# A change to a kernel

A Trainium2 kernel in Tile for eight cores. Each change is traced through the code before it is run; then its result is given, and at the end why.

## The inputs

From the reference program:

~~~python
kernel_name = 'mk_conv_seq_d2_conv_nchw384_ce5685'
~~~

The reference program's inputs, by name, type and shape, before any split over the cores:

~~~text
x: bfloat16 [4, 384, 48, 48]
L0_conv_conv_w: bfloat16 [384, 1, 7, 7]
L0_conv_bn_gamma: bfloat16 [384]
L0_conv_bn_beta: bfloat16 [384]
L0_conv_bn_mean: bfloat16 [384]
L0_conv_bn_var: bfloat16 [384]
L0_conv_ln_gamma: bfloat16 [384]
L0_conv_ln_beta: bfloat16 [384]
L0_conv_qkv_w: bfloat16 [1152, 384]
L0_conv_qkv_b: bfloat16 [1152]
L0_conv_proj_w: bfloat16 [384, 384]
L0_conv_proj_b: bfloat16 [384]
L1_conv_dw_w: bfloat16 [384, 1, 7, 7]
L1_conv_dw_b: bfloat16 [384]
L1_conv_ln_g: bfloat16 [384]
L1_conv_ln_b: bfloat16 [384]
L1_conv_w1: bfloat16 [384, 1536]
L1_conv_b1: bfloat16 [1536]
L1_conv_grn_g: bfloat16 [1536]
L1_conv_grn_b: bfloat16 [1536]
L1_conv_w2: bfloat16 [1536, 384]
L1_conv_b2: bfloat16 [384]
~~~

## The kernel

This version passes the check below.

~~~python
import ml_dtypes
import numpy as np
import concourse.bass as bass
import concourse.tile as tile
from concourse import mybir
from concourse.libnrt import PhysicalAddress, get_dma_mask_from_physical, logical_to_physical_core_id
from concourse.kernels.custom_comms.mesh import tile_mesh_allgather_device
F32 = mybir.dt.float32
BF = mybir.dt.bfloat16
I32 = mybir.dt.int32
AF = mybir.ActivationFunctionType
ALU = mybir.AluOpType
AX = mybir.AxisListType
ET = mybir.EngineType
GROUPS = [list(range(8))]
C, NT, NQ, HD, CH = 384, 2304, 1152, 48, 384
SCALE = HD ** -0.5
SAFE = 60.0
def input_shard_spec():
    return {"x": (("core_a", "core_b"), None, None, None)}
def _bf(a):
    return np.ascontiguousarray(np.asarray(a, dtype=np.float32).astype(ml_dtypes.bfloat16))
def _tables():
    ident = np.eye(128, dtype=np.float32)
    perm = np.zeros((128, 3, 512), np.float32)
    for c in range(C):
        h, d = divmod(c, HD)
        perm[c % 128, c // 128, h * 64 + d] = 1.0
    sel = np.zeros((128, 128), np.float32)
    sel[48, 0:64] = 1.0
    sel[112, 64:128] = 1.0
    m32 = np.zeros((128, 32), np.float32)
    for p in range(128):
        m32[p, p % 32] = 1.0
    blk = np.zeros((128, 32), np.float32)
    blk[0:48, 0::2] = 1.0
    blk[64:112, 1::2] = 1.0
    misc = np.concatenate([ident, sel, m32, blk], axis=1)
    edge = np.zeros((2, 128, 8), np.float32)
    for h in range(2):
        for p in range(128):
            s = p // 32
            for r in range(3):
                edge[h, p, r] = float(h) if r < 3 - s else 1.0
            for r in range(8, 12):
                edge[h, p, r - 5] = float(1 - h) if r >= 11 - s else 1.0
            edge[h, p, 7] = 1.0 if p in (48, 112) else 0.0
    pair = np.zeros((8, 128, 8), np.float32)
    for k in range(8):
        pair[k, :, k] = 1.0
        pair[k, :, k ^ 1] = 1.0
    return misc, perm, edge, pair
def kernel(tc, ins, outs):
    nc = tc.nc
    x = ins["x"]
    out = outs[0]
    misc_n, perm_n, edge_n, pair_n = _tables()
    misc_d = nc.inline_tensor(_bf(misc_n), name="misc_c")
    perm_d = nc.inline_tensor(_bf(perm_n), name="perm_c")
    edge_d = nc.inline_tensor(edge_n, name="edge_c")
    pair_d = nc.inline_tensor(pair_n, name="pair_c")
    zero_d = nc.inline_tensor(_bf(np.zeros((128, 3, 240))), name="zero_c")
    yland = [nc.dram_tensor(f"yland{i}", [8, C, CH], BF) for i in range(3)]
    x1d = nc.dram_tensor("x1d", [C, 32, 48], BF)
    pid = nc.partition_id()
    h = pid % 2
    partner = nc.s_assert_within(pid + 1 - 2 * h, 0, 7)
    def crow(j):
        return lin((2 - j) * 8, (2 * j - 2) * 8)
    def lin(a, b):
        return a + h * b if b > 0 else (a if b == 0 else (a + b) + (1 - h) * (-b))
    def gtok(j, dr):
        return lin((16 - 8 * j + dr) * 48, (8 + 16 * j) * 48)
    def ltok(j, dr):
        return lin((16 - 8 * j + dr) * 48, (16 * j - 16) * 48)
    with (
        tc.sbuf_pool(name="sb", bufs=1) as sb,
        tc.sbuf_pool(name="wk", bufs=2) as wk,
    ):
        cur = {}
        pro = tc.psum_pool(name="pp", bufs=7)
        cur["pool"], cur["bufs"] = pro.__enter__(), 7
        def psS():
            return cur["pool"].tile([128, 2, 512], F32, name="psS", bufs=2)
        def psO():
            return cur["pool"].tile([128, 2, 512], F32, name="psO", bufs=1)
        def psM(dt=F32, shape=(128, 512)):
            return cur["pool"].tile(list(shape), dt, name="psM", bufs=cur["bufs"])
        nc.scalar.preload_act_table_set("natural_log_exp_and_others")
        x_sb = sb.tile([128, 3, NQ], BF, name="x_sb")
        x_ot = sb.tile([128, 3, NQ], BF, name="x_ot", tag="x1")
        xr = x[0].rearrange("(t p) h w -> p t (h w)", p=128)
        xg = x[0].rearrange("(g c) h w -> c g (h w)", c=32)
        misc = sb.tile([128, 320], BF, name="misc")
        ident, sel, m32, blk = misc[:, 0:128], misc[:, 128:256], misc[:, 256:288], misc[:, 288:320]
        edge = sb.tile([128, 8], F32, name="edge")
        pairm = sb.tile([128, 8], F32, name="pairm")
        wqkp = sb.tile([128, 3, 3, 512], BF, name="wqkp", tag="tW")
        wqT, wkT, perm = wqkp[:, 0], wqkp[:, 1], wqkp[:, 2]
        qkvw = sb.tile([96, 12, C], BF, name="qkvw", tag="tB")
        pw = sb.tile([128, 3, C], BF, name="pw", tag="pw")
        EARLY = [("L0_conv_ln_gamma", 3), ("L0_conv_ln_beta", 3), ("L0_conv_bn_gamma", 3), ("L0_conv_bn_beta", 3),
                 ("L0_conv_bn_mean", 3), ("L0_conv_bn_var", 3), ("L0_conv_proj_b", 3)]
        LATE = [("L1_conv_dw_b", 3), ("L1_conv_ln_g", 3), ("L1_conv_ln_b", 3), ("L1_conv_b2", 3), ("L1_conv_b1", 12),
                ("L1_conv_grn_g", 12), ("L1_conv_grn_b", 12)]
        PCOL = {}
        n0 = 8
        for nm, k in EARLY:
            PCOL[nm] = n0
            n0 += k
        n1 = 0
        for nm, k in LATE:
            PCOL[nm] = 36 + n1
            n1 += k
        prow0 = sb.tile([n0, 128], BF, name="prow0")
        prow1 = sb.tile([n1, 128], BF, name="prow1")
        prm = sb.tile([128, 36 + n1], F32, name="prm")
        grnb = sb.tile([128, 12], BF, name="grnb")
        vbp = sb.tile([128, 4], BF, name="vbp")
        pb = sb.tile([128, 3], F32, name="pb")
        def load_row(eng, nm, k, t, r0):
            eng.dma_start(out=t[r0 : r0 + k, :], in_=ins[nm].rearrange("(t p) -> t p", p=128))
        nc.vector.memset(prow0[0:8, :], 0.0)
        v_sb = sb.tile([128, 18, 8, 64], BF, name="v_sb", tag="tV")
        pwT = sb.tile([128, 4, C], BF, name="pwT")
        ones = sb.tile([128, 128], BF, name="ones")
        nc.scalar.dma_start(out=misc[:], in_=misc_d[:, :])
        for j in range(3):
            nc.sync.dma_start(out=x_sb[:, :, j * CH : (j + 1) * CH], in_=xr[:, :, bass.ds(gtok(j, 0), CH)])
        def load_taps(w, name, eng):
            t = sb.tile([128, 12, 56], BF, name="taps", tag="taps")
            nc.vector.memset(t[:], 0.0)
            wf = w.rearrange("(g c) o kh kw -> c g (o kh kw)", c=32)
            for s in range(4):
                eng.dma_start(out=t[32 * s : 32 * s + 32, :, 0 : 49 - 7 * s], in_=wf[:, :, 7 * s : 49])
            return t
        taps0 = load_taps(ins["L0_conv_conv_w"], "taps0", nc.scalar)
        nc.scalar.dma_start(out=qkvw[:], in_=ins["L0_conv_qkv_w"].rearrange("(j o) c -> o j c", o=96))
        xsl = []
        def xs_tile():
            t = sb.tile([128, 12, 12, 48], BF, name="xs", tag="xs", bufs=2)
            return t
        def load_xs0(j, engs):
            t = xs_tile()
            for s in range(4):
                if not isinstance(engs, (list, tuple)):
                    engs = [engs] * 4
                eng = engs[s]
                dst = t[32 * s : 32 * s + 32].rearrange("c g h w -> c g (h w)")
                if j < 2:
                    eng.dma_start(out=dst, in_=xg[:, :, bass.ds(gtok(j, s - 3), 576)])
                else:
                    if s < 3:
                        eng.dma_start(out=dst[:, :, 0 : (3 - s) * 48], in_=xg[:, :, bass.ds(h * ((37 + s) * 48), (3 - s) * 48)])
                    eng.dma_start(out=dst[:, :, (3 - s) * 48 : (11 - s) * 48], in_=xg[:, :, bass.ds(h * (40 * 48), 384)])
                    eng.dma_start(out=dst[:, :, (11 - s) * 48 :], in_=xg[:, :, bass.ds(8 * 48 + h * (36 * 48), (s + 1) * 48)])
            return t
        nc.vector.memset(ones[:], 1.0)
        nc.vector.memset(wqkp[:, 0:2], 0.0)
        nc.vector.memset(v_sb[:], 0.0)
        nc.vector.memset(v_sb[:, :, :, 48:49], 1.0)
        nc.vector.memset(pwT[:], 0.0)
        xs00 = load_xs0(0, [nc.sync, nc.scalar, nc.sync, nc.scalar])
        nc.gpsimd.dma_start(out=x_ot[:], in_=xr[:, :, bass.ds((1 - h) * NQ, NQ)])
        nc.gpsimd.dma_start(out=perm, in_=perm_d[:, :, :])
        r0 = 8
        for nm, k in EARLY:
            load_row(nc.sync, nm, k, prow0, r0)
            r0 += k
        qb = ins["L0_conv_qkv_b"]
        for i in range(2):
            nc.sync.dma_start(
                out=prow0[4 * i : 4 * i + 4, :].rearrange("r (s z) -> r s z", s=2)[:, :, 0:48],
                in_=qb[768 * i : 768 * i + 384].rearrange("(r s d) -> r s d", s=2, d=48))
        nc.sync.dma_start(out=edge[:], in_=edge_d[bass.ds(h, 1), :, :].rearrange("a p f -> p (a f)"))
        xs01 = load_xs0(1, nc.sync)
        nc.sync.dma_start(out=pw[:], in_=ins["L0_conv_proj_w"].rearrange("(j o) c -> o j c", o=128))
        nc.sync.dma_start(out=pairm[:], in_=pair_d[bass.ds(pid, 1), :, :].rearrange("a p f -> p (a f)"))
        r0 = 0
        for nm, k in LATE:
            load_row(nc.sync, nm, k, prow1, r0)
            r0 += k
        taps1 = load_taps(ins["L1_conv_dw_w"], "taps1", nc.sync)
        x1v = x1d[:, :, :].rearrange("(t p) h w -> p t (h w)", p=128)
        x1g = x1d[:, :, :].rearrange("(g c) h w -> c g (h w)", c=32)
        nc.sync.dma_start(out=x1v[:, :, 0:144], in_=zero_d[:, :, 0:144])
        nc.sync.dma_start(out=x1v[:, :, 27 * 48 :], in_=zero_d[:, :, :])
        eps6 = sb.tile([128, 2], F32, name="eps6")
        nc.vector.memset(eps6[:, 0:1], 1e-6)
        nc.vector.memset(eps6[:, 1:2], 1e-5)
        def P(nm, j):
            return prm[:, PCOL[nm] + j : PCOL[nm] + j + 1]
        def diag_part(wd, taps, k, eng):
            src = taps[:].rearrange("p g (a k) -> p (g a) k", a=2)[:, :, 0:7]
            eng.tensor_tensor(
                wd[:, 6 * k : 6 * k + 6],
                src[:, 6 * k : 6 * k + 6].unsqueeze(3).to_broadcast([128, 6, 7, 32]),
                m32.unsqueeze(1).unsqueeze(1).to_broadcast([128, 6, 7, 32]),
                ALU.mult,
            )
        wd0 = sb.tile([128, 24, 7, 32], BF, name="wd0", tag="wd0")
        for k in range(4):
            diag_part(wd0, taps0, k, nc.vector)
        bn = sb.tile([128, 9], F32, name="bn")
        def params0():
            pt0 = psM(BF, (128, 128))
            nc.tensor.transpose(pt0[:, 0:n0], prow0[:], ident[0:n0, 0:n0])
            nc.vector.tensor_copy(prm[:, 0:n0], pt0[:, 0:n0])
            nc.vector.tensor_copy(vbp[:], prm[:, 4:8])
            c_g, c_b, c_m, c_v = (PCOL["L0_conv_bn_" + n] for n in ("gamma", "beta", "mean", "var"))
            nc.scalar.activation(bn[:, 6:9], prm[:, c_v : c_v + 3], AF.Ln, bias=eps6[:, 1:2])
            nc.scalar.activation(bn[:, 6:9], bn[:, 6:9], AF.Exp, scale=-0.5)
            nc.vector.tensor_mul(bn[:, 0:3], bn[:, 6:9], prm[:, c_g : c_g + 3])
            nc.vector.tensor_mul(bn[:, 6:9], bn[:, 0:3], prm[:, c_m : c_m + 3])
            nc.vector.tensor_sub(bn[:, 3:6], prm[:, c_b : c_b + 3], bn[:, 6:9])
        wvT = sb.tile([128, 3, C], BF, name="wvT")
        def wtrans():
            for t in range(3):
                for i, dst in enumerate((wkT, wqT, wvT)):
                    b0 = {0: 4, 1: 0, 2: 8}[i]
                    pt = psM(BF, (128, 4, 96))
                    for j in range(4):
                        nc.tensor.transpose(pt[:, j, :], qkvw[:, b0 + j, 128 * t : 128 * t + 128], ident[0:96, 0:96])
                    if i < 2:
                        o = dst[:, t, :].rearrange("p (h z) -> p h z", z=64)[:, :, 0:48]
                        nc.scalar.copy(o, pt[:].rearrange("p j (s d) -> p (j s) d", s=2))
                    else:
                        nc.scalar.copy(dst[:, t, :], pt[:].rearrange("p j o -> p (j o)"))
        def run(*micro):
            for m in micro:
                for _, f in m:
                    f()
        class LN:
            def __init__(self, src, dst, gname, bname, main):
                self.src, self.dst, self.g, self.b, self.main = src, dst, gname, bname, main
                self.n = CH
            def s1(self):
                def mm(t):
                    if t == 0:
                        self.mu_ps = psM()
                        if callable(self.src):
                            self.src = self.src()
                    nc.tensor.matmul(self.mu_ps[:, 0:CH], ones[:], self.src[:, t, :], start=(t == 0), stop=(t == 2))
                    if t == 2:
                        mu = wk.tile([128, CH], BF, name="mu")
                        if self.main:
                            nc.vector.tensor_scalar(mu[:], self.mu_ps[:, 0:CH], 1.0 / C, None, ALU.mult)
                        else:
                            nc.scalar.activation(mu[:], self.mu_ps[:, 0:CH], AF.Copy, scale=1.0 / C)
                        self.xc = wk.tile([128, 3, CH], BF, name="xc", bufs=3)
                        nc.vector.tensor_tensor(self.xc[:], self.src, mu[:].unsqueeze(1).to_broadcast([128, 3, CH]), ALU.subtract)
                        self.sq = wk.tile([128, 3, CH], BF, name="sq", bufs=2)
                        if self.main:
                            nc.vector.tensor_tensor(self.sq[:], self.xc[:], self.xc[:], ALU.mult)
                        else:
                            nc.scalar.activation(self.sq[:], self.xc[:], AF.Square)
                return [(200, lambda t=t: mm(t)) for t in range(3)]
            def s2(self):
                def mm(t):
                    if t == 0:
                        self.v_ps = psM()
                    nc.tensor.matmul(self.v_ps[:, 0:CH], ones[:], self.sq[:, t, :], start=(t == 0), stop=(t == 2))
                return [(200, lambda t=t: mm(t)) for t in range(3)]
            def s3(self):
                def f():
                    xc, dst = self.xc, self.dst
                    lnv = wk.tile([128, CH], F32, name="lnv", bufs=1)
                    nc.scalar.activation(lnv[:], self.v_ps[:, 0:CH], AF.Ln, bias=eps6[:, 0:1], scale=1.0 / C)
                    rstd = wk.tile([128, CH], BF, name="rstd")
                    nc.scalar.activation(rstd[:], lnv[:], AF.Exp, scale=-0.5)
                    nc.vector.tensor_tensor(xc[:], xc[:], rstd[:].unsqueeze(1).to_broadcast([128, 3, CH]), ALU.mult)
                    eng = nc.vector if self.main else nc.gpsimd
                    for t in range(3):
                        eng.tensor_scalar(dst[:, t, :], xc[:, t, :], P(self.g, t), P(self.b, t), ALU.mult, ALU.add)
                return [(0, f)]
        WAIT = [(200, None)]
        def ln_fill(l):
            return l.s1() + WAIT * 9 + l.s2() + WAIT * 5 + l.s3()
        ORDER = [(0, 3), (1, 3)] + [(a, d) for a in range(2) for d in (2, 4, 1, 5, 0, 6)]
        def conv_part(acc, xin, wd, t, idx):
            av = acc[:, 0:CH].rearrange("p (r w) -> p r w", w=48)
            for i in idx:
                a, d = ORDER[i]
                off = d - 3
                j0, j1 = max(0, -off), 48 - max(0, off)
                for g4 in range(4):
                    g = 4 * t + g4
                    nc.tensor.matmul(
                        av[32 * g4 : 32 * g4 + 32, :, j0:j1],
                        wd[:, 2 * g + a, d, :],
                        xin[:, g, 4 * a : 4 * a + 8, j0 + off : j1 + off],
                        start=(i == 0),
                        stop=(i == len(ORDER) - 1),
                        tile_position=(0, 32 * g4),
                        skip_group_check=True,
                    )
        WARM = 18
        xn = sb.tile([128, 3, NT], BF, name="xn", tag="tA")
        zn = sb.tile([128, 3, NQ], BF, name="zn", tag="tZ")
        q_sb = sb.tile([128, 4, NQ], BF, name="q_sb", tag="tQ")
        k_sb = sb.tile([128, 4, NT], BF, name="k_sb", tag="tK")
        attn = sb.tile([128, 4, NQ], BF, name="attn")
        def sl(c):
            return slice(c * CH, (c + 1) * CH)
        def conv(xin, wd, t, evac):
            box = {}
            def f(i):
                if i == 0:
                    box["acc"] = psM()
                conv_part(box["acc"], xin(), wd, t, (i,))
                if i == 13:
                    evac(box["acc"][:, 0:CH])
            return [(200, lambda i=i: f(i)) for i in range(14)]
        def conv0(xin, zc, t):
            return conv(xin, wd0, t, lambda acc: nc.vector.tensor_scalar(
                zc()[:, t, :], acc, bn[:, t : t + 1], bn[:, 3 + t : 4 + t], ALU.mult, ALU.add))
        def accum(mms, evac):
            box = {}
            def f(i):
                if i == 0:
                    box["acc"] = psM()
                a, b = mms[i]
                nc.tensor.matmul(box["acc"][:, 0:CH], a, b, start=(i == 0), stop=(i == len(mms) - 1))
                if i == len(mms) - 1:
                    evac(box["acc"][:, 0:CH])
            return [(200, lambda i=i: f(i)) for i in range(len(mms))]
        def kproj(r, c, act=False):
            def evac(acc):
                if act:
                    nc.scalar.activation(k_sb[:, r, sl(c)], acc, AF.Identity, bias=edge[:, 7:8])
                else:
                    nc.vector.tensor_scalar(k_sb[:, r, sl(c)], acc, edge[:, 7:8], None, ALU.add)
            return accum([(wkT[:, t, 128 * r : 128 * r + 128], xn[:, t, sl(c)]) for t in range(3)], evac)
        def qproj(r, q):
            ts = [t for t in range(3) if 96 * r < 128 * t + 128 and 96 * r + 96 > 128 * t]
            return accum(
                [(wqT[:, t, 128 * r : 128 * r + 128], xn[:, t, sl(q)]) for t in range(3)]
                + [(perm[:, t, 128 * r : 128 * r + 128], zn[:, t, sl(q)]) for t in ts],
                lambda acc: nc.vector.tensor_scalar(q_sb[:, r, sl(q)], acc, prm[:, r : r + 1], None, ALU.add))
        def vproj(kt):
            return accum(
                [(xn[:, t, 128 * kt : 128 * kt + 128], wvT[:, t, :]) for t in range(3)],
                lambda acc: nc.vector.tensor_copy(v_sb[:, kt, :, 0:48], acc.rearrange("p (h d) -> p h d", d=48)))
        lns = []
        for c in range(6):
            src = x_sb if c < 3 else x_ot
            lns.append(LN(src[:, :, sl(c % 3)], xn[:, :, sl(c)], "L0_conv_ln_gamma", "L0_conv_ln_beta", False))
        NV = 4
        zc0 = wk.tile([128, 3, CH], BF, name="zc")
        lz = LN(zc0[:], zn[:, :, sl(0)], "L0_conv_ln_gamma", "L0_conv_ln_beta", False)
        cv = [conv0(lambda: xs00, lambda: zc0, t) for t in range(3)]
        L = lns
        def kp(c):
            return kproj(0, c, act=True)
        def vp(*ks):
            for k in ks:
                run(vproj(k))
        with tc.manual_schedule(engines={ET.PE}):
            warm = psM()
            for i in range(WARM):
                nc.tensor.matmul(warm[:, 0:512], ones[:], wqkp[:, 0, 0, :], start=True, stop=True)
            wtrans()
            run(L[0].s1(), L[1].s1(), L[0].s2(), L[2].s1())
            params0()
            run(L[0].s3(), L[1].s2(), L[1].s3(), L[2].s2(), L[2].s3(), kp(0), kp(1), cv[0], kp(2), L[3].s1(), cv[1], L[3].s2(), L[3].s3())
            run(L[4].s1(), cv[2], L[4].s2(), L[4].s3(), L[5].s1(), lz.s1(), kp(3), L[5].s2(), kp(4), lz.s2(), lz.s3(), L[5].s3())
            vp(*range(NV))
            run(kp(5), qproj(0, 0))
        w1 = sb.tile([128, 3, 1536], BF, name="w1", tag="tB")
        nc.sync.dma_start(out=w1[:], in_=ins["L1_conv_w1"].rearrange("(t p) f -> p t f", p=128))
        pt1 = psM(BF, (128, 128))
        nc.tensor.transpose(pt1[:, 0:n1], prow1[:], ident[0:n1, 0:n1])
        nc.vector.tensor_copy(prm[:, 36 : 36 + n1], pt1[:, 0:n1])
        nc.vector.tensor_copy(grnb[:], prm[:, PCOL["L1_conv_grn_b"] : PCOL["L1_conv_grn_b"] + 12])
        wd1 = sb.tile([128, 24, 7, 32], BF, name="wd1")
        def pw_tr(r):
            box = {}
            def f(j):
                if j == 0:
                    box["pt"] = psM(BF, (128, 3, 128))
                pt = box["pt"]
                for s in range(2):
                    c0 = 96 * r + 48 * s
                    nc.tensor.transpose(pt[64 * s : 64 * s + 48, j, :], pw[:, j, c0 : c0 + 48], ident)
                if j == 2:
                    for s in range(2):
                        nc.vector.tensor_copy(pwT[64 * s : 64 * s + 48, r, :], pt[64 * s : 64 * s + 48].rearrange("p j o -> p (j o)"))
            return [(200, lambda j=j: f(j)) for j in range(3)]
        def pbias():
            def f():
                acc = psM()
                for t in range(3):
                    for r in range(4):
                        nc.tensor.matmul(acc[:, t : t + 1], pwT[:, r, 128 * t : 128 * t + 128], vbp[:, r : r + 1], start=(r == 0), stop=(r == 3))
                c0 = PCOL["L0_conv_proj_b"]
                nc.vector.tensor_tensor(pb[:], acc[:, 0:3], prm[:, c0 : c0 + 3], ALU.add)
            return [(600, f)]
        x1 = sb.tile([128, 3, NQ], BF, name="x1", tag="x1")
        def proj(q, t):
            return accum(
                [(pwT[:, r, 128 * t : 128 * t + 128], attn[:, r, sl(q)]) for r in range(4)],
                lambda acc: nc.vector.scalar_tensor_tensor(
                    x1[:, t, sl(q)], acc, pb[:, t : t + 1], x_sb[:, t, sl(q)], ALU.add, ALU.add))
        pro.__exit__(None, None, None)
        main = tc.psum_pool(name="ps", bufs=1, reuse_waits="tile")
        cur["pool"], cur["bufs"] = main.__enter__(), 2
        LAG = 2
        NOW = 10 ** 6
        BATCH = 600
        def attention(units, fillers, rate):
            steps = [(q, r, kt) for (q, r) in units for kt in range(18)]
            flat = [(dl, c, f) for dl, m in fillers for c, f in m]
            for k in range(len(flat) - 2, -1, -1):
                flat[k] = (min(flat[k][0], flat[k + 1][0]),) + flat[k][1:]
            pend, late = {}, []
            budget, fi, n, av, last, i = 0.0, 0, len(steps), 0, -9, 0
            O = None
            while True:
                if i < n:
                    q, r, kt = steps[i]
                    S = psS()
                    for par in range(2):
                        b = 64 * par
                        for c in range(2):
                            k0 = 128 * kt + 64 * c
                            nc.tensor.matmul(
                                S[64 * c : 64 * c + 64, par, 0:CH],
                                k_sb[b : b + 64, r, k0 : k0 + 64],
                                q_sb[b : b + 64, r, sl(q)],
                                start=True, stop=True, tile_position=(b, 64 * c),
                            )
                    pt = wk.tile([128, 2, CH], BF, name="pt", bufs=6)
                    nc.scalar.activation(pt[:], S[:, :, 0:CH], AF.Exp, scale=SCALE)
                    pend[i] = pt
                done = 0
                while av < n and av <= i - LAG and done < 2:
                    q, r, kt = steps[av]
                    if kt == 0 and i < last + 3:
                        break
                    if kt == 0:
                        O = psO()
                    pt = pend.pop(av)
                    for half in range(2):
                        for par in range(2):
                            nc.tensor.matmul(
                                O[64 * par : 64 * par + 64, half, 0:CH],
                                v_sb[64 * half : 64 * half + 64, kt, 2 * r + par, :],
                                pt[64 * half : 64 * half + 64, par, :],
                                start=(kt == 0), stop=(kt == 17), tile_position=(64 * half, 64 * par),
                            )
                    if kt == 17:
                        last = i
                        o0 = wk.tile([128, CH], F32, name="o0", bufs=1)
                        nc.vector.tensor_copy(o0[:], O[:, 0, 0:CH])
                        ou = wk.tile([128, CH], BF, name="ou")
                        nc.vector.tensor_tensor(ou[:], o0[:], O[:, 1, 0:CH], ALU.add)
                        def norm(q=q, r=r, ou=ou):
                            bc = psM()
                            nc.tensor.matmul(bc[:, 0:CH], sel, ou[:], start=True, stop=True)
                            rec = wk.tile([128, CH], F32, name="rec", bufs=1)
                            nc.vector.reciprocal(rec[:], bc[:, 0:CH])
                            nc.vector.tensor_tensor(attn[:, r, sl(q)], ou[:], rec[:], ALU.mult)
                        late.append((i + 3, norm))
                    av += 1
                    done += 1
                while late and late[0][0] <= i:
                    late.pop(0)[1]()
                budget += rate
                forced = fi < len(flat) and flat[fi][0] <= i
                if budget >= BATCH or forced:
                    while fi < len(flat) and (flat[fi][0] <= i or budget >= flat[fi][1] > 0 or flat[fi][1] == 0):
                        _, c, f = flat[fi]
                        budget -= c
                        if f is not None:
                            f()
                        fi += 1
                    budget = max(budget, -600.0)
                i += 1
                if av == n and not late and fi == len(flat):
                    break
        bx = {}
        def do(f):
            return (NOW, [(0, f)])
        def mask_slot2(t):
            for i, rr in enumerate((0, 1, 2, 8, 9, 10, 11)):
                nc.gpsimd.tensor_scalar(t[:, :, rr, :], t[:, :, rr, :], edge[:, i : i + 1], None, ALU.mult)
        def start_slot2():
            bx["xs2"] = load_xs0(2, nc.sync)
        def zc_new(k):
            bx["zc%d" % k] = wk.tile([128, 3, CH], BF, name="zc")
        kmx = sb.tile([128, 9], F32, name="kmx")
        bsq = {}
        def bound_sq(i):
            def f():
                t = wk.tile([128, 4, CH], BF, name="bsq", bufs=1)
                src = k_sb[:, :, sl(i)] if i < 6 else q_sb[:, :, sl(i - 6)]
                nc.gpsimd.tensor_tensor(t[:], src, src, ALU.mult)
                bsq[i] = t
            return do(f)
        def bound(i):
            def f():
                acc = psM()
                for r in range(4):
                    nc.tensor.matmul(acc[32 * r : 32 * r + 32, 0:CH], blk, bsq[i][:, r], start=True, stop=True, tile_position=(0, 32 * r))
                nc.vector.reduce_max(kmx[:, i : i + 1], acc[:, 0:CH], axis=AX.X)
            return (NOW, [(200, f)])
        fill = []
        for kt in range(NV, 18):
            fill.append((kt, vproj(kt)))
        for r in range(1, 4):
            for c in range(6):
                fill.append((18 * r + 3 * c - 3, kproj(r, c)))
                if c == 0:
                    fill.append((18 * r - 3, qproj(r, 0)))
        fill.append(do(lambda: zc_new(1)))
        for t in range(3):
            fill.append((NOW, conv0(lambda: xs01, lambda: bx["zc1"], t)))
        l1 = LN(lambda: bx["zc1"][:], zn[:, :, sl(1)], "L0_conv_ln_gamma", "L0_conv_ln_beta", True)
        fill += [do(start_slot2), bound_sq(0), (NOW, l1.s1() + WAIT)]
        for r in range(4):
            fill.append((NOW, pw_tr(r)))
        fill.append((NOW, l1.s2() + WAIT))
        fill.append((NOW, pbias() + WAIT * 3 + l1.s3()))
        fill += [bound(0), bound_sq(1), (NOW, WAIT * 10)]
        for r in range(4):
            fill.append((72 + 18 * r - 3, qproj(r, 1)))
        fill += [bound(1), do(lambda: mask_slot2(bx["xs2"])), bound_sq(2), do(lambda: zc_new(2))]
        for t in range(3):
            m = conv0(lambda: bx["xs2"], lambda: bx["zc2"], t)
            fill.append((NOW, m[0:7]))
            fill.append(do(lambda t=t: diag_part(wd1, taps1, t, nc.gpsimd)))
            fill.append((NOW, m[7:14]))
            fill += [bound(2 + t), bound_sq(3 + t)]
        l2 = LN(lambda: bx["zc2"][:], zn[:, :, sl(2)], "L0_conv_ln_gamma", "L0_conv_ln_beta", True)
        fill += [(NOW, l2.s1() + WAIT * 6), bound(5), bound_sq(6), (NOW, l2.s2() + WAIT * 5 + l2.s3()),
                 do(lambda: diag_part(wd1, taps1, 3, nc.gpsimd)), (NOW, WAIT * 6)]
        for r in range(4):
            fill.append((NOW if r else 144 - 3, qproj(r, 2)))
        fill += [bound(6), bound_sq(7), (NOW, WAIT * 12), bound(7), bound_sq(8), (NOW, WAIT * 14), bound(8)]
        bad_i = sb.tile([1, 1], I32, name="bad_i")
        def verdict():
            mm = wk.tile([128, 4], F32, name="mm")
            nc.vector.reduce_max(mm[:, 0:1], kmx[:, 0:6], axis=AX.X)
            nc.vector.reduce_max(mm[:, 1:2], kmx[:, 6:9], axis=AX.X)
            nc.vector.tensor_tensor(mm[:, 2:3], mm[:, 0:1], mm[:, 1:2], ALU.mult)
            ind = wk.tile([128, 1], BF, name="ind")
            nc.vector.tensor_scalar(ind[:], mm[:, 2:3], float((SAFE / SCALE) ** 2), None, ALU.is_lt)
            acc = psM()
            nc.tensor.matmul(acc[0:1, 0:1], ind[:], ones[:, 0:1], start=True, stop=True)
            nc.vector.tensor_scalar(bad_i[:], acc[0:1, 0:1], -1.0, 128.0, ALU.mult, ALU.add)
        fill.append((NOW, [(300, verdict)]))
        UNITS = [(q, r) for q in range(3) for r in range(4)]
        FIRST = 9
        with tc.manual_schedule(engines={ET.PE, ET.Activation, ET.Pool}):
            attention(UNITS[:FIRST], fill, 380.0)
        bad = nc.values_load(bad_i[0:1, 0:1], min_val=0, max_val=128)
        with tc.If(bad > 0):
            for r in range(4):
                for qt in range(9):
                    qs = slice(qt * 128, qt * 128 + 128)
                    mc = wk.tile([128, 128], BF, name="mc")
                    nc.vector.memset(mc[:], 0.0)
                    for s in range(2):
                        b = 64 * s
                        mx = wk.tile([128, 8], F32, name="mx")
                        for c in range(6):
                            acc = psM()
                            nc.tensor.matmul(acc[:, 0:CH], q_sb[b : b + 64, r, qs], k_sb[b : b + 64, r, sl(c)], start=True, stop=True, tile_position=(b, 0))
                            nc.vector.reduce_max(mx[:, c : c + 1], acc[:, 0:CH], axis=AX.X)
                        nc.vector.reduce_max(mx[:, 6:7], mx[:, 0:6], axis=AX.X)
                        nc.vector.tensor_scalar(mc[:, 48 + b : 49 + b], mx[:, 6:7], -1.0, None, ALU.mult)
                    acc = psM()
                    nc.tensor.matmul(acc[:, 0:128], mc[:], ident, start=True, stop=True)
                    nc.vector.tensor_tensor(q_sb[:, r, qs], q_sb[:, r, qs], acc[:, 0:128], ALU.add)
            attention(UNITS[:FIRST], [], 0.0)
        ss = sb.tile([128, 3, 12], F32, name="ss")
        yn = sb.tile([128, 3, NQ], BF, name="yn", tag="tZ")
        def x1_store(q):
            nc.sync.dma_start(out=x1v[:, :, bass.ds(ltok(q, 3), CH)], in_=x1[:, :, sl(q)])
        def load_xs1(q):
            t = xs_tile()
            for s in range(4):
                nc.sync.dma_start(out=t[32 * s : 32 * s + 32].rearrange("c g h w -> c g (h w)"),
                                  in_=x1g[:, :, bass.ds(ltok(q, s), 576)])
            return t
        bnd = sb.tile([128, 2, 3, 144], BF, name="bnd", tag="pw")
        evh = sb.tile([128, 8, 864], BF, name="evh", tag="tA")
        xs1 = {}
        def halo():
            nc.gpsimd.tensor_copy(bnd[:, 0], x1[:, :, 0:144])
            nc.gpsimd.tensor_copy(bnd[:, 1], x1[:, :, 240:384])
            tile_mesh_allgather_device(tc, evh[:], bnd[:].rearrange("p a b c -> p (a b c)"), "R p f -> S p R f", replica_groups=GROUPS)
            ev = evh[:].rearrange("p r (e x) -> p (r e) x", e=2)
            nc.sync.dma_start(out=x1v[:, :, bass.ds(lin(27 * 48, -27 * 48), 144)],
                              in_=ev[:, bass.ds(partner * 2 + h, 1), :].rearrange("p e (t n) -> p (e t) n", t=3))
        zb = {}
        def zc_get(q):
            if q not in zb:
                zb[q] = wk.tile([128, 3, CH], BF, name="zc")
            return zb[q]
        def conv1(q, t):
            return conv(lambda: xs1[q], wd1, t, lambda acc: nc.vector.tensor_scalar(
                zc_get(q)[:, t, :], acc, P("L1_conv_dw_b", t), None, ALU.add))
        fill = []
        for q in (0, 1):
            for t in range(3):
                fill.append((3 + 3 * q + t, proj(q, t)))
            fill.append((8, [(0, lambda q=q: x1_store(q))]))
            if q == 0:
                fill.append((8, [(0, halo)]))
        fill.append((9, [(0, lambda: xs1.update({0: load_xs1(0)}))]))
        fill.append((NOW, WAIT * 80))
        for t in range(3):
            fill.append((NOW, conv1(0, t)))
        lb = LN(lambda: zc_get(0)[:], yn[:, :, sl(0)], "L1_conv_ln_g", "L1_conv_ln_b", True)
        fill.append((NOW, ln_fill(lb)))
        w2 = sb.tile([128, 12, C], BF, name="w2", tag="tW")
        nc.sync.dma_start(out=w2[:], in_=ins["L1_conv_w2"].rearrange("(t p) f -> p t f", p=128))
        with tc.manual_schedule(engines={ET.PE, ET.Activation}):
            attention(UNITS[FIRST:], fill, 500.0)
        for t in range(3):
            run(proj(2, t))
        x1_store(2)
        hha = sb.tile([128, 6, NQ], BF, name="hha", tag="tK")
        hhb = sb.tile([128, 6, NQ], BF, name="hhb", tag="tV")
        H = lambda f, s: (hha if f < 6 else hhb)[:, f % 6, s]
        junk = sb.tile([128, CH], BF, name="junk")
        for q in (1, 2):
            xs1[q] = load_xs1(q)
            for t in range(3):
                run(conv1(q, t))
            l = LN(zc_get(q)[:], yn[:, :, sl(q)], "L1_conv_ln_g", "L1_conv_ln_b", True)
            run(l.s1(), l.s2(), l.s3())
        for q in range(3):
            s = sl(q)
            for f in range(12):
                acc = psM()
                for t in range(3):
                    nc.tensor.matmul(acc[:, 0:CH], w1[:, t, 128 * f : 128 * f + 128], yn[:, t, s], start=(t == 0), stop=(t == 2))
                nc.scalar.activation(H(f, s), acc[:, 0:CH], AF.Gelu, bias=P("L1_conv_b1", f))
                nc.vector.scalar_tensor_tensor(
                    junk[:], H(f, s), 1.0, H(f, s), ALU.mult, ALU.mult, accum_out=ss[:, q, f : f + 1])
        gs = sb.tile([128, 12], F32, name="gs")
        nc.vector.tensor_tensor(gs[:], ss[:, 0], ss[:, 1], ALU.add)
        nc.vector.tensor_tensor(gs[:], gs[:], ss[:, 2], ALU.add)
        evg = sb.tile([128, 8, 12], F32, name="evg")
        tile_mesh_allgather_device(tc, evg[:], gs[:], "R p f -> S p R f", replica_groups=GROUPS)
        gt = sb.tile([128, 8, 12], F32, name="gt")
        nc.vector.tensor_tensor(gt[:], evg[:], pairm[:].unsqueeze(2).to_broadcast([128, 8, 12]), ALU.mult)
        gx = sb.tile([128, 12], F32, name="gx")
        nc.vector.reduce_sum(gx[:], gt[:].rearrange("p r f -> p f r"), axis=AX.X)
        nc.scalar.activation(gx[:], gx[:], AF.Sqrt)
        onef = sb.tile([128, 128], F32, name="onef")
        nc.vector.memset(onef[:], 1.0)
        gm_ps = psM()
        nc.tensor.matmul(gm_ps[:, 0:12], onef[:], gx[:], start=True, stop=True)
        gm = sb.tile([128, 1], F32, name="gm")
        nc.vector.reduce_sum(gm[:], gm_ps[:, 0:12], axis=AX.X)
        nc.vector.tensor_scalar(gm[:], gm[:], 1.0 / 1536, 1e-6, ALU.mult, ALU.add)
        nc.vector.reciprocal(gm[:], gm[:])
        cg = PCOL["L1_conv_grn_g"]
        mul = sb.tile([128, 12], F32, name="mul")
        nc.vector.scalar_tensor_tensor(mul[:], gx[:], gm[:], prm[:, cg : cg + 12], ALU.mult, ALU.mult)
        nc.vector.tensor_scalar(mul[:], mul[:], 1.0, None, ALU.add)
        w2s = sb.tile([128, 12, C], BF, name="w2s", tag="wd0")
        for f in range(12):
            nc.vector.tensor_scalar(w2s[:, f, :], w2[:, f, :], mul[:, f : f + 1], None, ALU.mult)
        b2 = sb.tile([128, 3], F32, name="b2")
        for t in range(3):
            acc = psM()
            for f in range(12):
                nc.tensor.matmul(acc[:, 0:1], w2[:, f, 128 * t : 128 * t + 128], grnb[:, f : f + 1], start=(f == 0), stop=(f == 11))
            nc.vector.tensor_tensor(b2[:, t : t + 1], acc[:, 0:1], P("L1_conv_b2", t), ALU.add)
        ypc = []
        y = sb.tile([128, 3, 3, CH], BF, name="y", tag="tQ")
        for q in range(3):
            s = sl(q)
            yt = y[:, q]
            for t in range(3):
                acc = psM()
                for f in range(12):
                    nc.tensor.matmul(acc[:, 0:CH], w2s[:, f, 128 * t : 128 * t + 128], H(f, s), start=(f == 0), stop=(f == 11))
                nc.vector.scalar_tensor_tensor(
                    yt[:, t, :], acc[:, 0:CH], b2[:, t : t + 1], x1[:, t, s], ALU.add, ALU.add)
            ypc.append(yt)
        lv = [yl[:, :, :].rearrange("r (t p) n -> r p t n", p=128) for yl in yland]
        ob = out[:, :, :, :].rearrange("b c (e h) w -> b e c (h w)", e=2)
        with tc.collective(replica_groups=GROUPS, shared_outs=[yl[:, :, :] for yl in yland], sems=3) as cc:
            for arm in tc.SwitchCoreId([ET.Pool], n=128):
                me = arm.logical % 8
                base = arm.logical - me
                def phys(r):
                    return logical_to_physical_core_id(base + r, arm.node_id_4, trn_type="TRN2")
                if me:
                    dst = PhysicalAddress.from_phys(phys(0), node_id=arm.node_id_4)
                    mask = get_dma_mask_from_physical(arm.pa.phys, phys(0))
                    for q in range(3):
                        cc.remote_dma(lv[q][me], ypc[q], remote_sem=cc.sems[q], pid=dst.pnc, routing_id=dst.rid, dma_engine_mask=mask)
                else:
                    cc.wait_entry_barrier(synchronizes=[yl[:, :, :] for yl in yland])
                    total = sum(get_dma_mask_from_physical(phys(r), phys(0)).bit_count() for r in range(1, 8))
                    for q in range(3):
                        nc.gpsimd.dma_start(out=lv[q][0], in_=ypc[q])
                        cc.wait_inc(cc.sems[q], total, acquire=[yland[q][:, :, :]])
                        for e in range(2):
                            c0 = (16 - 8 * q + e * (16 * q - 16)) * 48
                            nc.gpsimd.dma_start(
                                out=ob[:, e, :, c0 : c0 + CH],
                                in_=yland[q][:, :, :].rearrange("(b e) c n -> e b c n", e=2)[e])
        main.__exit__(None, None, None)
~~~

## The check

Each version is built for the chip and then run in the instruction-level simulator with its race detector on. The run must end, and the outputs must be finite and agree with the reference within bounds. A version can fail by a data race, a semaphore race, a deadlock, NaN or inf, wrong values, a read of memory that it has not written, or a refusal by the build. The simulator fills memory that was never written with NaN and refuses most reads of bytes that still belong to an earlier tile. Tile gives a tile its slot at its first write; tiles of one tag take their slots in the order in which the code first writes them, while other ready work may be reordered; a deadlock over slots is found when the kernel is built. The race detector takes semaphore waits and drains, with what follows from them, as order. Queue order serves between TensorE's matmuls and transposes, except in the row-tile case below; on another engine it does not order a compute instruction's write after an earlier compute instruction's read, whatever the distance. It also counts as data races, when nothing orders them, two engines on one PSUM bank and 32-partition quadrant, reads included; two matmuls from different row tiles of one tiling mode into one bank and quadrant; and two Pool instructions in which different Q7 cores both read or both write the same 16 partitions, the cores being counted from each operand's start partition. A wait on an engine's compute instruction covers its earlier compute instructions. Most reads of SBUF or PSUM bytes last written under another tensor's name are refused, padding included.

## Change 1, to the kernel above

~~~diff
--- before.py
+++ after.py
@@ -273,9 +273,13 @@
                     for t in range(3):
                         eng.tensor_scalar(dst[:, t, :], xc[:, t, :], P(self.g, t), P(self.b, t), ALU.mult, ALU.add)
                 return [(0, f)]
-        WAIT = [(200, None)]
+        WAIT = [(0, None)]
+        def mark(k):
+            return [(0, k)]
+        def after(k, n):
+            return [(0, (k, n))]
         def ln_fill(l):
-            return l.s1() + WAIT * 9 + l.s2() + WAIT * 5 + l.s3()
+            return l.s1() + mark("a") + after("a", 9) + l.s2() + mark("b") + after("b", 4) + l.s3()
         ORDER = [(0, 3), (1, 3)] + [(a, d) for a in range(2) for d in (2, 4, 1, 5, 0, 6)]
         def conv_part(acc, xin, wd, t, idx):
             av = acc[:, 0:CH].rearrange("p (r w) -> p r w", w=48)
@@ -409,9 +413,20 @@
         BATCH = 600
         def attention(units, fillers, rate):
             steps = [(q, r, kt) for (q, r) in units for kt in range(18)]
-            flat = [(dl, c, f) for dl, m in fillers for c, f in m]
+            nst = len(steps)
+            flat = [(min(dl, nst - 4), c, f) for dl, m in fillers for c, f in m]
             for k in range(len(flat) - 2, -1, -1):
                 flat[k] = (min(flat[k][0], flat[k + 1][0]),) + flat[k][1:]
+            cum = [0.0]
+            for _, c, _f in flat:
+                cum.append(cum[-1] + c)
+            marks = {}
+            def needed(i):
+                best = 0.0
+                for k in range(fi, len(flat)):
+                    if k + 1 == len(flat) or flat[k + 1][0] != flat[k][0]:
+                        best = max(best, (cum[k + 1] - cum[fi]) / max(1, flat[k][0] - i))
+                return best
             pend, late = {}, []
             budget, fi, n, av, last, i = 0.0, 0, len(steps), 0, -9, 0
             O = None
@@ -465,16 +480,23 @@
                     done += 1
                 while late and late[0][0] <= i:
                     late.pop(0)[1]()
-                budget += rate
-                forced = fi < len(flat) and flat[fi][0] <= i
-                if budget >= BATCH or forced:
-                    while fi < len(flat) and (flat[fi][0] <= i or budget >= flat[fi][1] > 0 or flat[fi][1] == 0):
+                budget += max(rate, needed(i))
+                if budget >= BATCH or i >= n:
+                    while fi < len(flat):
                         _, c, f = flat[fi]
-                        budget -= c
-                        if f is not None:
-                            f()
+                        if isinstance(f, tuple):
+                            if i < marks.get(f[0], -99) + f[1] and i < n:
+                                break
+                        else:
+                            if budget < c and i < n:
+                                break
+                            budget -= c
+                            if isinstance(f, str):
+                                marks[f] = i
+                            elif f is not None:
+                                f()
                         fi += 1
-                    budget = max(budget, -600.0)
+                    budget = min(budget, 300.0)
                 i += 1
                 if av == n and not late and fi == len(flat):
                     break
@@ -505,38 +527,67 @@
                 nc.vector.reduce_max(kmx[:, i : i + 1], acc[:, 0:CH], axis=AX.X)
             return (NOW, [(200, f)])
         fill = []
+        A = lambda m: fill.append((NOW, m))
         for kt in range(NV, 18):
             fill.append((kt, vproj(kt)))
+        A(mark("k"))
+        fill.append(do(lambda: zc_new(1)))
+        kq = [[kproj(r, c) for c in range(6)] for r in range(4)]
         for r in range(1, 4):
             for c in range(6):
-                fill.append((18 * r + 3 * c - 3, kproj(r, c)))
+                fill.append((18 * r + 3 * c - 3, kq[r][c]))
                 if c == 0:
                     fill.append((18 * r - 3, qproj(r, 0)))
-        fill.append(do(lambda: zc_new(1)))
-        for t in range(3):
-            fill.append((NOW, conv0(lambda: xs01, lambda: bx["zc1"], t)))
+            if r < 3:
+                A(conv0(lambda: xs01, lambda: bx["zc1"], r - 1))
+            if r == 3:
+                A(conv0(lambda: xs01, lambda: bx["zc1"], 2))
         l1 = LN(lambda: bx["zc1"][:], zn[:, :, sl(1)], "L0_conv_ln_gamma", "L0_conv_ln_beta", True)
-        fill += [do(start_slot2), bound_sq(0), (NOW, l1.s1() + WAIT)]
+        fill += [do(start_slot2), bound_sq(0)]
+        A(l1.s1() + mark("l"))
         for r in range(4):
-            fill.append((NOW, pw_tr(r)))
-        fill.append((NOW, l1.s2() + WAIT))
-        fill.append((NOW, pbias() + WAIT * 3 + l1.s3()))
-        fill += [bound(0), bound_sq(1), (NOW, WAIT * 10)]
-        for r in range(4):
-            fill.append((72 + 18 * r - 3, qproj(r, 1)))
-        fill += [bound(1), do(lambda: mask_slot2(bx["xs2"])), bound_sq(2), do(lambda: zc_new(2))]
-        for t in range(3):
-            m = conv0(lambda: bx["xs2"], lambda: bx["zc2"], t)
-            fill.append((NOW, m[0:7]))
-            fill.append(do(lambda t=t: diag_part(wd1, taps1, t, nc.gpsimd)))
-            fill.append((NOW, m[7:14]))
-            fill += [bound(2 + t), bound_sq(3 + t)]
+            A(pw_tr(r))
+        A(after("l", 8) + l1.s2() + mark("m"))
+        A(pbias())
+        A(after("m", 4) + l1.s3() + mark("n"))
+        fill += [bound(0), bound_sq(1), do(lambda: mask_slot2(bx["xs2"])), do(lambda: zc_new(2))]
+        m0 = [conv0(lambda: bx["xs2"], lambda: bx["zc2"], t) for t in range(3)]
+        A(after("n", 6))
+        fill.append((72 - 2, qproj(0, 1)))
+        A(bound(1)[1])
+        fill.append(bound_sq(2))
+        A(m0[0])
+        fill.append(do(lambda: diag_part(wd1, taps1, 0, nc.gpsimd)))
+        fill.append((90 - 2, qproj(1, 1)))
+        A(bound(2)[1])
+        fill.append(bound_sq(3))
+        A(m0[1])
+        fill.append(do(lambda: diag_part(wd1, taps1, 1, nc.gpsimd)))
+        A(bound(3)[1])
+        fill.append(bound_sq(4))
+        fill.append((108 - 2, qproj(2, 1)))
+        A(m0[2])
         l2 = LN(lambda: bx["zc2"][:], zn[:, :, sl(2)], "L0_conv_ln_gamma", "L0_conv_ln_beta", True)
-        fill += [(NOW, l2.s1() + WAIT * 6), bound(5), bound_sq(6), (NOW, l2.s2() + WAIT * 5 + l2.s3()),
-                 do(lambda: diag_part(wd1, taps1, 3, nc.gpsimd)), (NOW, WAIT * 6)]
-        for r in range(4):
-            fill.append((NOW if r else 144 - 3, qproj(r, 2)))
-        fill += [bound(6), bound_sq(7), (NOW, WAIT * 12), bound(7), bound_sq(8), (NOW, WAIT * 14), bound(8)]
+        A(mark("c") + after("c", 3) + l2.s1() + mark("d"))
+        A(bound(4)[1])
+        fill.append(bound_sq(5))
+        fill.append((126 - 2, qproj(3, 1)))
+        A(after("d", 8) + l2.s2() + mark("e"))
+        A(bound(5)[1])
+        A(after("e", 4) + l2.s3() + mark("f"))
+        fill.append(do(lambda: diag_part(wd1, taps1, 2, nc.gpsimd)))
+        fill.append(do(lambda: diag_part(wd1, taps1, 3, nc.gpsimd)))
+        A(after("f", 6))
+        fill.append((138, qproj(0, 2)))
+        for r in range(1, 4):
+            A(qproj(r, 2))
+        fill += [bound_sq(6)]
+        A(mark("g") + after("g", 7))
+        fill += [bound(6), bound_sq(7)]
+        A(mark("g2") + after("g2", 7))
+        fill += [bound(7), bound_sq(8)]
+        A(mark("g3") + after("g3", 7))
+        A(bound(8)[1])
         bad_i = sb.tile([1, 1], I32, name="bad_i")
         def verdict():
             mm = wk.tile([128, 4], F32, name="mm")
@@ -552,7 +603,7 @@
         UNITS = [(q, r) for q in range(3) for r in range(4)]
         FIRST = 9
         with tc.manual_schedule(engines={ET.PE, ET.Activation, ET.Pool}):
-            attention(UNITS[:FIRST], fill, 380.0)
+            attention(UNITS[:FIRST], fill, 330.0)
         bad = nc.values_load(bad_i[0:1, 0:1], min_val=0, max_val=128)
         with tc.If(bad > 0):
             for r in range(4):
@@ -609,7 +660,8 @@
             if q == 0:
                 fill.append((8, [(0, halo)]))
         fill.append((9, [(0, lambda: xs1.update({0: load_xs1(0)}))]))
-        fill.append((NOW, WAIT * 80))
+        fill.append((9, mark("h")))
+        fill.append((NOW, after("h", 24)))
         for t in range(3):
             fill.append((NOW, conv1(0, t)))
         lb = LN(lambda: zc_get(0)[:], yn[:, :, sl(0)], "L1_conv_ln_g", "L1_conv_ln_b", True)
@@ -617,7 +669,7 @@
         w2 = sb.tile([128, 12, C], BF, name="w2", tag="tW")
         nc.sync.dma_start(out=w2[:], in_=ins["L1_conv_w2"].rearrange("(t p) f -> p t f", p=128))
         with tc.manual_schedule(engines={ET.PE, ET.Activation}):
-            attention(UNITS[FIRST:], fill, 500.0)
+            attention(UNITS[FIRST:], fill, 300.0)
         for t in range(3):
             run(proj(2, t))
         x1_store(2)
~~~

### Trace

1. The diff, hunk by hunk.
- Hunk 1: `WAIT` now costs 0. `mark(k)` and `after(k, n)` are new list items holding a string or a tuple. `ln_fill` uses them.
- Hunk 2: `flat` caps deadlines at `nst - 4`, and `cum`, `marks` and `needed(i)` are new.
- Hunk 3: the drain loop. The `forced` path goes, items run only on budget, and an `after` tuple blocks the queue.
- Hunk 4: the filler list of the first attention is reordered. It touches psM (2 slots), bsq (1 slot), zc (2), xs (2), `q_sb`, `k_sb`, `wd1`, `kmx`.
- Hunk 5: the rate goes from 380 to 330.
- Hunks 6 and 7: mark "h", `after("h", 24)`, and the rate goes from 500 to 300.

2. Do the new Python objects evaluate safely? `needed` reads `fi` of the enclosing function, which is assigned before the first call. `run(...)` calls every `f()`, but only lists from `s1`, `s2`, `s3`, `conv`, `accum` reach it, so no string is called. With an empty filler list the range `range(-2, -1, -1)` is empty and `needed` returns 0. `A(bound(1)[1])` takes the list out of the pair. Nothing fails here.

3. Does any tile order break? bsq has one slot: `bound_sq(0)`, `bound(0)`, `bound_sq(1)`, `bound(1)`, `bound_sq(2)`, and so on to `bound_sq(8)`, `bound(8)`. Each reader is queued before the next writer. For psM, one filler group is open at a time (`v_ps` between s2 and s3, with `pbias` or `bound(5)` opened and closed inside one call), and `norm` opens and closes within a call. Since no `norm` falls inside those calls, at most two tiles are live. zc1, zc2 and xs2 are written before their readers in list order. List order is sound; what remains is when the list reaches each item.

4. Which items must meet a step of the attention? Step i first emits S, reading `k_sb[b : b + 64, r, k0 : k0 + 64]` and `q_sb[b : b + 64, r, sl(q)]`, and only afterwards drains fillers. So `qproj(0, 1)` must be emitted at step 71 at the latest, because step 72 is (q, r, kt) = (1, 0, 0). Before the diff, `flat[fi][0] <= i` drained items at their deadline whatever the budget. That is gone: the only overrides now are `i >= n`, with n = 9 * 18 = 162.

5. Costs, from the start of the list. `vproj(4..17)`: 14 * 600 = 8400. `kproj(1,0)` 600 and `qproj(1,0)` (5 matmuls) 1000 bring 10000, all by deadline 15 after the suffix minimum. `kproj(1,1..5)` end at 13000. A conv of 14 * 200 = 2800, `kproj(2,0)` and `qproj(2,0)` end at 17400 by 33. `kproj(2,1..5)` end at 20400. Conv, `kproj(3,0)` and `qproj(3,0)` (800) end at 24600 by 51. `kproj(3,1..5)` end at 27600 by 66. Third conv: 30400. `l1.s1()`: 31000, then mark "l". `pw_tr`: 33400. `after("l", 8)`, s2: 34000, mark "m". `pbias`: 34600. `after("m", 4)`, s3, mark "n". `bound(0)`: 34800. `after("n", 6)`, then `fill.append((72 - 2, qproj(0, 1)))`: 35600 by deadline 70.

6. First trips. At i = 0, `needed` is max(10000/15 = 667, 17400/33 = 527, 24600/51 = 482, 35600/70 = 509), so budget 667 passes BATCH, `vproj(4)` runs, and 67 is left. At i = 1 the first group gives 9400/14 = 671, budget 738, 600 spent. At i = 14 the divisor is 1, so the 10000 group completes there. The `vproj` and early `kproj` uses are met with room.

7. Middle trips. At i = 15: (35600 - 10000)/55 = 465 per step; the 33 group asks 7400/18 = 411, the 51 group 14600/36 = 406. So about 465 per step is granted. `kproj(2,0)` at 17400 falls near step 30, before its use at 36. `kproj(3,0)` at 24600 falls near step 46, before 54. `kproj(3,5)` is near step 52. No key column is late.

8. When is mark "l" reached? 21000 past the 10000 point at 465 gives about 45 steps, so near step 59. The unspent budget counted twice in `needed` speeds this a little: some 300 over a shrinking divisor gives a few hundred units, about one step. So "l" falls near 58 to 59.

9. What do the `after` items then demand? The tuple branch is `if i < marks.get(f[0], -99) + f[1] and i < n: break`. No deadline is tested in it, and `needed` counts cost only, where an `after` costs 0. From l at 58: s2 and "m" at 66 at the earliest, s3 and "n" at 70, `qproj(0, 1)` at 76. To be in time, "l" would have to stand at 71 - 18 = 53. By step 53 the granted total is about 10000 + 39 * 465 = 28100 plus a few hundred, short of 31000 by over 2000. The gap exceeds any rounding of the batches.

10. Could those bytes have another writer? `q_sb` has no memset. Before step 72 only `qproj(r, 0)` for r = 0..3 ran, writing `q_sb[:, r, sl(0)]`, columns 0 to 383. The S matmuls at step 72 read columns 384 to 767 of r = 0. PE is under `manual_schedule`, so its emitted order stands, and dependency tracking of an earlier read with a later write yields only read-before-write. The Trainium skill's VectorE page says waits protect a read after a write, but here the write is issued after the read, so no wait can supply the value.

11. The remaining places, briefly. `qproj(1,1)` is needed by 89 and may also slip, but that is met later. In the second attention the proj, store, halo and load order is unchanged, "h" precedes its `after`, and `i >= n` flushes the tail. Operands and engines are unchanged there.

12. Weighing. The late `qproj(0, 1)` is fixed by the emission arithmetic at build time, so it holds on every schedule, and it is the earliest use missed. The forecast is that step 72 reads `q_sb` columns nobody has written. The NaN fill would carry on from there into S and `pt`, but the read of unwritten memory comes first.

Verdict before the run: it reads memory that it has not written, or goes out of bounds (chance of passing: 7 in 100).

### Result

The version read memory that it had not written, or went out of bounds.

~~~text
concourse.bass_interp.WorkerFailure: Worker process crashed during simulation: 1 (exit code 1), 2 (exit code 1), 3 (exit code 1), 4 (exit code 1), 5 (exit code 1), 6 (exit code 1), 7 (exit code 1), 8 (exit code 1)
Worker 1 raised RuntimeError: Attempt to read data for sbuf tensor q_sb_219 (id: 33) accessed memory that's uninitialized
(The other workers' errors are in this exception's `raised`, and on stderr.)
~~~

## Trying a fix

Steps 4 and 9 found it: the read of uninitialized `q_sb` is the S matmul of step 72, while `after("l", 8)`, `after("m", 4)` and `after("n", 6)` hold `qproj(0, 1)` beyond deadline 70. Both `break` tests are made to yield to the deadline, which covers the later `qproj` calls too.

~~~diff
--- before.py
+++ after.py
@@ -482,12 +482,12 @@
                     late.pop(0)[1]()
                 budget += max(rate, needed(i))
-                if budget >= BATCH or i >= n:
+                if budget >= BATCH or i >= n or (fi < len(flat) and flat[fi][0] <= i):
                     while fi < len(flat):
                         _, c, f = flat[fi]
                         if isinstance(f, tuple):
-                            if i < marks.get(f[0], -99) + f[1] and i < n:
+                            if i < marks.get(f[0], -99) + f[1] and i < n and flat[fi][0] > i:
                                 break
                         else:
-                            if budget < c and i < n:
+                            if budget < c and i < n and flat[fi][0] > i:
                                 break
                             budget -= c
@@ -497,5 +497,5 @@
                                 f()
                         fi += 1
-                    budget = min(budget, 300.0)
+                    budget = max(min(budget, 300.0), -600.0)
                 i += 1
                 if av == n and not late and fi == len(flat):
~~~

Through the suffix minimum, every item before `qproj(0, 1)` is due by step 70, so its write is emitted before step 72 reads it; deadlines 88, 106, 124 and 138 protect the later queries. List order stays, so `bsq`, `zc` and `psM` keep their lifetimes. The main risk is `norm` falling while `v_ps` is open, leaving no spare `psM` slot, or another fault of the new order that this one hid. Passing is likely. Chance of passing: 85 in 100.

The patched version passed the check.

The run confirms that the forced deadlines remove the unwritten read and that neither feared fault showed; the patched version was not run on a chip. The patch cures the fault and gives up the `after` gaps once a deadline is due. The -600.0 clamp was not tested alone. Deadline 138 covers only `qproj(0, 2)`; the cap `nst - 4` covers the other slot-2 queries. Counting the gaps in `needed` is another place to mend.

## Why change 1 failed

The deciding rule comes from the code: under Tile, outside a run-time loop, emitted order fixes the data flow, and no wait that Tile adds orders a read after a write emitted later. Before the change, a deadline that had come due released a filler whatever its budget, and an empty `WAIT` item could not hold it back. A chip would be harmed, since the matmul would take whatever lay in SBUF.

The trace in hindsight. Steps 4 and 9 decided it, and the costs of step 5 recount as written. The message settles that `q_sb` was read unwritten; it does not give the step, so 72 rests on the arithmetic. Step 11 left `qproj(1,1)` as a possible second lateness; the failing version never ran that far, and the patched version forces it by its deadline.

To carry over. When a filler queue gains minimum-gap items and loses its deadline override, work out from the costs and the gaps together the step at which each item comes out, counting work that runs inside a gap only once, and compare that step with the step that first reads the result.
